# A change to a kernel

A Trainium2 kernel in raw Bass. Each change is traced through the code before it is run; then its result is given, and at the end why.

## The inputs

From the reference program:

~~~python
kernel_name = 'mk_perceiver_d1_seqx_r2_0fbcc1'
~~~

The reference program's inputs, by name, type and shape:

~~~text
x: float32 [1, 256, 512]
ctx_1024: float32 [1, 25088, 512]
L0_xattn_Wk: float32 [512, 512]
L0_xattn_Wv: float32 [512, 512]
L0_xattn_bv: float32 [512]
L0_xattn_Wq: float32 [512, 512]
L0_xattn_bq: float32 [512]
L0_xattn_Wo: float32 [512, 512]
L0_xattn_bo: float32 [512]
L0_attn_W1: float32 [512, 512]
L0_attn_W2: float32 [512, 512]
L0_attn_bias: float32 [512]
L0_attn_embeddings_table: float32 [21, 512]
L0_ffn_router_w: float32 [8, 512]
L0_ffn_expert_bias: float32 [8]
L0_ffn_w1: float32 [8, 1024, 512]
L0_ffn_w3: float32 [8, 1024, 512]
L0_ffn_w2: float32 [8, 512, 1024]
L0_ffn_sw1: float32 [2, 1024, 512]
L0_ffn_sw3: float32 [2, 1024, 512]
L0_ffn_sw2: float32 [2, 512, 1024]
~~~

## The kernel

This version passes the check below. Parts that the changes do not touch are left out, as marked.

~~~python
from contextlib import ExitStack
import math
import concourse.bass as bass
from concourse import mybir
P = 128
F32 = mybir.dt.float32
F16 = mybir.dt.float16
U32 = mybir.dt.uint32
ALU = mybir.AluOpType
ACT = mybir.ActivationFunctionType
AX = mybir.AxisListType
D = 512
DC = D // P
TOK = 256
TB = TOK // P
# ... lines 16 to 21 left out
FIRST = 9
TAPS = 21
SPLIT_TAP = 5
PE_TAPS = [(3, j) for j in range(1, TAPS)] + [(2, j) for j in range(SPLIT_TAP, TAPS)]
PAIRED = 18
LATER = range(PAIRED, TAPS)
# ... lines 28 to 31 left out
NE = 8
NS = 2
NX = NS + NE
ND = NS + 2
NC = NX - ND
CAPS = [2 * ((2 * TOK // (r + 1) + 1) // 2) for r in range(NE - NC, NE)]
WIDE = max(CAPS)
OFFS = [sum(CAPS[:r]) for r in range(NC + 1)]
HID = 1024
HB = HID // P
HH = HID // 2
PIECE = 2048
PIECES = 3 * 4096 // PIECE
RING = 2 * PIECES + 2
SEQ = [0, 1, 9, 2, 8, 3, 7, 4, 6, 5]
# ... lines 47 to 53 stand in the diff
          6: {0: [(7, 2)], 2: [(7, 3)], 7: [(7, 4)]},
          7: {0: [(7, 5)], 2: [(8, 0)], 3: [(8, 1)], 4: [(8, 2)], 5: [(8, 3)], 6: [(8, 4)], 7: [(8, 5)]},
          8: {0: [(9, 0)], 2: [(9, 1)], 4: [(9, 2)], 5: [(9, 3)], 7: [(9, 4)]},
          9: {4: [(9, 5)]}}
SC = 1.0 / math.sqrt(D)
LN_P = 12 * math.log(2.0)
WSC = 64.0
EPS = 1e-5
def need(eng, sem, count):
    if not (isinstance(count, int) and count <= 0):
        eng.wait_ge(sem, count)
def perceiver_kernel(nc, x, ctx_nat, ctx_t, wmats, bq, bv, bo, bias, table, router, ebias, wexp, out):
    with ExitStack() as keep:
        def sb(name, shape, dt, stack=keep):
            return stack.enter_context(nc.sbuf_tensor(name, shape, dt))
        def sem(name):
            return keep.enter_context(nc.semaphore(name))
        ident = sb("ident", [P, P], F32)
        mid_rows = ExitStack()
        x1 = sb("x1", [P, TB, D], F32, mid_rows)
        bo_b = sb("bo_b", [P, D], F32, mid_rows)
        bias_b = sb("bias_b", [P, D], F32, mid_rows)
# ... lines 76 to 78 left out
        ebias_b = sb("ebias_b", [P, NE], F32)
        bq_sb = sb("bq_sb", [P, DC], F32)
        bv_sb = sb("bv_sb", [P, DC], F32)
        table_sb = sb("table_sb", [P, DC, TAPS], F32)
        router_sb = sb("router_sb", [P, DC, NE], F32)
# ... lines 84 to 98 left out
        ones16 = sb("ones16", [P, P], F16)
# ... lines 100 to 108 left out
        comb = sb("comb", [P, TB, NX], F32)
# ... lines 110 to 122 left out
        placeT = sb("placeT", [P, NC + 1, TOK], F16)
# ... lines 124 to 127 left out
        yh = sb("yh", [P, 2, D], F16)
        yl = sb("yl", [P, 2, D], F16)
# ... lines 130 to 145 left out
        land = sb("land", [P, DC // 2, D], F32, att)
# ... lines 147 to 156 left out
        xpad = sb("xpad", [P, DC, TAPS - 1 + TOK], F32, memory)
        memory.close()
        wraw4 = sb("wraw4", [P, PIECE], F32)
        memory_end = sb("memory_end", [P, DC * (TAPS - 1 + 2 * TOK) - PIECE], F32)
        t2 = sb("t2", [P, DC, TOK], F32)
        macc = sb("macc", [P, TB, D], F32)
        xTh = sb("xTh", [P, DC, TOK], F16)
        xTl = sb("xTl", [P, DC, TOK], F16)
        mid = ExitStack()
        t1h = sb("t1h", [P, DC, TOK], F16, mid)
        t1l = sb("t1l", [P, DC, TOK], F16, mid)
        xph = sb("xph", [P, DC, TAPS - 1 + TOK], F16, mid)
        xpl = sb("xpl", [P, DC, TAPS - 1 + TOK], F16, mid)
        mid.close()
        sil = sb("sil", [P, 2, TOK], F32)
        hf = sb("hf", [P, 4, TOK], F32)
        hh = sb("hh", [P, 4, TOK], F16)
        hl = sb("hl", [P, 4, TOK], F16)
        mid_end = sb("mid_end", [P, 2 * (TAPS - 1) * DC // 2], F32)
        wl = sb("wl", [P, 2, PIECES, PIECE], F16)
        xn = prob[:, :, 0:D]
        x_sb = rawN[:, 1, 4:6, :]
# ... lines 179 to 185 stand in the diff
        def cols(bank):
            return ps[:, bank:bank + 2, :].rearrange("p a (b t) -> p (a b) t", t=TOK)
        def square(m):
            parts = wts[:, m].rearrange("p c n -> p (c n)").bitcast(F16).rearrange("p (s c n) -> p s c n", s=2, n=D)
            return parts[:, 0], parts[:, 1]
        landing = [wraw[:, k] for k in range(4)] + [wraw4[:], wraw5[:]]
        tokens = [TOK if col < ND else CAPS[col - ND] for col in SEQ]
        gathers = [e for e in range(NX) if SEQ[e] >= ND]
        turn_of = {e: k for k, e in enumerate(gathers)}
        def spans(e):
            return [(q * P, min(tokens[e], q * P + P)) for q in range((tokens[e] + P - 1) // P)]
        def slab(n):
            n %= RING
            if n < 2 * PIECES:
                return wh[:, n // PIECES, n % PIECES], wl[:, n // PIECES, n % PIECES]
# ... lines 201 to 206 stand in the diff
            return [t[:, (c % 2) * HID + b * P:(c % 2) * HID + (b + 1) * P] for t in slab(PIECES * e + 2 * m + c // 2)]
        def w2(e, b):
            return [t[:, (b % 4) * D:(b % 4 + 1) * D] for t in slab(PIECES * e + 4 + b // 4)]
        s_x = [sem(f"s_x{b}") for b in range(TB)]
        s_wq = [sem(f"s_wq{i}") for i in range(2)]
        s_again = sem("s_again")
# ... lines 213 to 218 left out
        s_small = sem("s_small")
# ... lines 220 to 224 left out
        s_xph = sem("s_xph")
        s_xpl = sem("s_xpl")
        s_x3 = sem("s_x3")
# ... lines 228 to 234 stand in the diff
        s_iota = sem("s_iota")
        s_init = sem("s_init")
        s_dve = sem("s_dve")
        s_stats = sem("s_stats")
        s_mean = sem("s_mean")
        s_var = sem("s_var")
        s_std = sem("s_std")
        s_norm = sem("s_norm")
# ... lines 243 to 249 stand in the diff
        s_qh = sem("s_qh")
        s_ql = sem("s_ql")
        s_hiT = sem("s_hiT")
# ... lines 253 to 279 left out
        s_placed = sem("s_placed")
# ... lines 281 to 283 left out
        s_yh = sem("s_yh")
        s_yl = sem("s_yl")
        s_cs = sem("s_cs")
# ... lines 287 to 294 left out
        s_h2 = sem("s_h2")
        s_Y = sem("s_Y")
        s_macc = sem("s_macc")
        s_out = sem("s_out")
        PAIR_TILES = [(0, 2), (2, 4), (4, 6), (6, 7)]
        tok_view = lambda a: a.rearrange("o (b p) d -> p (o b) d", p=P)
        block = keep.enter_context(nc.Block())
        @block.sync
        def _(sp):
            sp.dma_start(x_sb[:, 0], tok_view(x)[:, 0]).then_inc(s_x[0], 16)
            sp.dma_start(wts[:, 0, 0:2], wmats[0][:, 0:2]).then_inc(s_wq[0], 16)
            sp.dma_start(wts[:, 1], wmats[1]).then_inc(s_wk, 16)
            def load_t(g, slot):
                sp.dma_start(rawT[:, slot], ctx_t[g]).then_inc(s_rawT[slot], 16)
            def load_n(g, slot):
                sp.dma_start(rawN[:, slot], ctx_nat[g]).then_inc(s_rawN[slot], 16)
            def split_t(count):
                sp.wait_ge(s_hiT, 4 * count)
                sp.wait_ge(s_loT, 4 * count)
            def split_n(count):
                sp.wait_ge(s_hiN, 4 * count)
                sp.wait_ge(s_loN, 4 * count)
# ... lines 317 to 324 stand in the diff
                need(sp, s_sql, k)
                c = 2 * (k % 2)
                sp.dma_start(land[:], wmats[2 + k // 2][:, c:c + 2]).then_inc(s_land, 16)
            def turn(n, b):
                sp.wait_ge(s_ph, 2 * n + b + 1)
                need(sp, s_PV, 2 * n + b - 1)
                sp.dma_start_transpose(pTh[:, :, b * P:(b + 1) * P], ph[:, b]).then_inc(s_pT[b], 16)
                sp.wait_ge(s_pl, 2 * n + b + 1)
                sp.dma_start_transpose(pTl[:, :, b * P:(b + 1) * P], pl[:, b]).then_inc(s_pT[b], 16)
            def window(n, par, more_t=True, more_n=True, square=None):
# ... lines 335 to 341 left out
                if square is not None:
# ... lines 343 to 346 left out
            sp.wait_ge(s_qh, 2)
            sp.wait_ge(s_ql, 2)
            load_n(1, 1)
            turn(0, 0)
            for n in range(1, NG):
                if n == FIRST:
                    sp.dma_start(x1[:], tok_view(x)).then_inc(s_again, 16)
                window(n, n % 2, more_t=(n < NG - 2), more_n=(n < NG - 1), square=n - 1 if n < FIRST else None)
            turn(NG - 1, 1)
            def load_piece(expert, k):
                sp.dma_start(landing[k], wexp[expert, :, k * PIECE:(k + 1) * PIECE]).then_inc(s_wraw[k], 16)
# ... lines 358 to 361 left out
            sp.wait_ge(s_xpl, 2)
            sp.wait_ge(s_htl, DC)
            load_piece(0, 4)
            sp.wait_ge(s_norm, 3 * TB)
            load_piece(0, 5)
            for k in range(PIECES):
                sp.wait_ge(s_wlo, k + 1)
                load_piece(1, k)
            sp.wait_ge(s_order, 1)
            for e in range(NS, NX):
                r = SEQ[e] - NS
                routed = sp.value_load(order[0:1, r:r + 1], min_val=0, max_val=NE - 1)
# ... lines 374 to 383 stand in the diff
            pool.wait_ge(s_ident, 1)
            nc.gpsimd.affine_select(out=ident[:], in_=ident[:], compare_op=ALU.not_equal, fill=1.0, base=0,
                                    pattern=[[-1, P]], channel_multiplier=1).then_inc(s_ident, 1)
            nc.gpsimd.iota(iota8[:], pattern=[[1, NE]], base=0, channel_multiplier=0,
                           allow_small_or_imprecise_dtypes=True).then_inc(s_iota, 1)
            nc.gpsimd.memset(comb[:, :, 0:NS], 1.0 / (WSC * WSC)).then_inc(s_iota, 1)
            nc.gpsimd.iota(iota_s[:], pattern=[[1, WIDE]], base=0, channel_multiplier=0,
                           allow_small_or_imprecise_dtypes=True).then_inc(s_iota, 1)
            nc.gpsimd.memset(ones16[:], 1.0).then_inc(s_iota, 1)
            pool.wait_ge(s_iota, 4)
            nc.gpsimd.affine_select(out=before16[:], in_=ones16[:], compare_op=ALU.is_gt, fill=0.0, base=0,
                                    pattern=[[1, P]], channel_multiplier=-1).then_inc(s_iota, 1)
# ... lines 396 to 412 stand in the diff
                    pool.wait_ge(s_diag, 3 * n)
                nc.gpsimd.tensor_scalar(dtap[:], ident[:], table_sb[:, c, j:j + 1], WSC, ALU.mult, ALU.mult)\
                    .then_inc(s_diag, 1)
                pool.wait_ge(s_diag, 3 * n + 1)
# ... lines 417 to 424 stand in the diff
                act.wait_ge(s_var, m + 1)
                nc.scalar.activation(std[:, m % TB:m % TB + 1], var_e[:, m % TB:m % TB + 1], ACT.Sqrt)\
                    .then_inc(s_std, 1)
            def hi_t(g, par, c):
                nc.scalar.activation(cTh[:, par, c], rawT[:, par, c], ACT.Copy).then_inc(s_hiT, 1)
            def hi_n(par, j):
                a, b = PAIR_TILES[j]
                nc.scalar.activation(cNh[:, par, a:b], rawN[:, par, a:b], ACT.Copy).then_inc(s_hiN, 1)
            def landed(sems, g, par):
                act.wait_ge(sems[par], (g - par) * 8 + 16)
            def softmax(n, par, b):
                act.wait_ge(s_ref, 4 * n + 2 * b + 2)
                need(act, s_acc, 2 * n + b - 3)
                nc.scalar.activation(alpha[:, par, b:b + 1], dm[:, par, b:b + 1], ACT.Exp, scale=SC).then_inc(s_alpha, 1)
                scores = psS[:, 2 * b:2 * b + 2, 0:HALF]
                need(act, s_pT[b], 32 * n)
                nc.scalar.activation(ph[:, b].rearrange("p (h k) -> p h k", h=2), scores, ACT.Exp,
                                     bias=nb[:, par, b:b + 1], scale=SC).then_inc(s_ph, 1)
                need(act, s_pl, 2 * n + b - 1)
                nc.scalar.activation(prob[:, b].rearrange("p (h k) -> p h k", h=2), scores, ACT.Exp,
                                     bias=nb[:, par, b:b + 1], scale=SC,
                                     accum_out=rs[:, par, b:b + 1]).then_inc(s_exp, 1)
            act.dma_start(x_sb[:, 1], tok_view(x)[:, 1]).then_inc(s_x[1], 16)
# ... lines 448 to 452 left out
            nc.scalar.activation(xnT[:, 2:4], cols(4)[:, 2:4], ACT.Copy).then_inc(s_eva, 1)
# ... lines 454 to 459 left out
            for h in range(2):
                act.wait_ge(s_pe, 3 + h)
                for c in (2 * h, 2 * h + 1):
                    nc.scalar.activation(qph[:, c], cols(6)[:, c], ACT.Identity, bias=bq_sb[:, c:c + 1]).then_inc(s_qph, 1)
# ... lines 464 to 478 left out
            def square_hi(k):
# ... lines 480 to 483 left out
                nc.scalar.activation(square(k // 2)[0][:, c:c + 2], land[:], ACT.Copy, scale=WSC).then_inc(s_sqh, 1)
            def window(n, par, more_t=True, square=None):
                for b in range(TB):
# ... lines 487 to 492 left out
                    if b == 0:
                        landed(s_rawN, n, par)
                        need(act, s_PV, 2 * n - 2)
# ... lines 496 to 498 left out
                if square is not None:
                    square_hi(square)
            for n in range(1, FIRST):
                window(n, n % 2, square=n - 1)
# ... lines 503 to 510 stand in the diff
                f, j = divmod(n - RING, PIECES)
                if n >= RING:
                    act.wait_ge(s_H if j < 4 else s_h2, HB * f + (4 if j == 4 else HB))
                act.wait_ge(s_wraw[k], 16 * e + 16)
                nc.scalar.activation(slab(n)[0], landing[k], ACT.Copy, scale=WSC).then_inc(s_whi, 1)
            act.wait_ge(s_PV, 2 * NG)
            split_hi(0, 0)
            for h in range(2):
                act.wait_ge(s_pe, 7 + h)
                nc.scalar.activation(t1h[:, 2 * h:2 * h + 2], cols(0)[:, 2 * h:2 * h + 2], ACT.Copy).then_inc(s_eva, 1)
            split_hi(0, 1)
            split_hi(0, 2)
            for c in range(DC):
                act.wait_ge(s_pe, 9 + c // 2)
                nc.scalar.activation(xph[:, c, TAPS - 1:], cols(2)[:, c], ACT.Identity, bias=bv_sb[:, c:c + 1],
                                     scale=1.0 / WSC).then_inc(s_zh, 1)
# ... lines 527 to 530 left out
            nc.scalar.activation(xph[:, 2:4, TAPS - 1:], cols(0)[:, 2:4], ACT.Copy).then_inc(s_xph, 1)
            nc.scalar.activation(xpad[:, 2:4, TAPS - 1:], cols(0)[:, 2:4], ACT.Copy).then_inc(s_x3, 1)
            act.wait_ge(s_ev, 6)
            nc.scalar.activation(xph[:, 0:2, TAPS - 1:], xpad[:, 0:2, TAPS - 1:], ACT.Copy).then_inc(s_xph, 1)
            act.wait_ge(s_pe, 15)
            nc.scalar.activation(t1h[:, 3], ps[:, 6, 0:TOK], ACT.Copy, scale=1.0 / WSC).then_inc(s_hth, 1)
            act.wait_ge(s_zero, SUMMED[0])
            nc.scalar.activation(t1h[:, 0], t1[:, 0], ACT.Copy).then_inc(s_hth, 1)
            act.wait_ge(s_zero, len(DVE_TAPS) + 1)
            nc.scalar.activation(t1h[:, 2], t1[:, 2], ACT.Copy).then_inc(s_hth, 1)
            act.wait_ge(s_zero, len(DVE_TAPS) + 2)
            nc.scalar.activation(t1h[:, 1], t1[:, 1], ACT.Copy).then_inc(s_hth, 1)
            root(4)
            root(5)
            for h in range(2):
                act.wait_ge(s_pe, 19 + h)
                nc.scalar.activation(xTh[:, 2 * h:2 * h + 2], cols(6)[:, 2 * h:2 * h + 2], ACT.Copy).then_inc(s_xh, 1)
# ... lines 548 to 554 left out
            def hidden_hi(i):
# ... lines 556 to 558 left out
                nc.scalar.activation(hh[:, slot, 0:n], hf[:, slot, 0:n], ACT.Copy).then_inc(s_hh, 1)
# ... lines 560 to 573 left out
            def rows_hi(e):
                g = turn_of[e]
                act.wait_ge(s_h2, HB * e + HB)
                need(act, s_cs, TB * g)
                for q, (lo, hi) in enumerate(spans(e)):
                    last = nc.scalar.activation(yh[0:hi - lo, q], ps[0:hi - lo, 4 + q, :], ACT.Copy, scale=1.0 / WSC)
                last.then_inc(s_yh, 1)
            for e in range(NX):
                for b in range(HB):
                    i = HB * e + b
                    silu(i, b % 4, tokens[e])
                    if i > 0:
                        hidden_hi(i - 1)
                    if b == 2 and e - 1 in turn_of:
                        rows_hi(e - 1)
# ... lines 589 to 591 left out
                    if (e, b) == (0, 2):
                        nc.scalar.activation(xnh[:], acc[:], ACT.Copy).then_inc(s_xnh, 1)
                    if e + 1 in turn_of:
                        if b == (7 if e == 1 else 3):
                            gathered_rows(e + 1, 0)
                        elif b == 4 and tokens[e + 1] > P:
                            gathered_rows(e + 1, 1)
                    ahead, at = divmod(i + 1, HB)
                    for f, k in SPLITS.get(ahead, {}).get(at, []):
# ... lines 601 to 607 stand in the diff
            steps = [0]
            def done(ins):
                steps[0] += 1
                ins.then_inc(s_dve, 1)
                dve.wait_ge(s_dve, steps[0])
            def norm(m, src, dst, make):
                made = [0] * TB
                for b in range(TB):
# ... lines 616 to 621 left out
                    if b == 0:
                        need(dve, s_dve, made[0])
# ... lines 624 to 626 left out
                need(dve, s_dve, made[1])
                V.bn_stats(stats[:, 1], src[:, 1]).then_inc(s_stats, 1)
                dve.wait_ge(s_mean, m + 1)
                V.tensor_scalar(var_e[:, 0:1], mv[:, 0, 1:2], EPS, None, ALU.add).then_inc(s_var, 1)
# ... lines 631 to 633 left out
                V.tensor_scalar(var_e[:, 1:2], mv[:, 1, 1:2], EPS, None, ALU.add).then_inc(s_var, 1)
                for b in range(TB):
                    dve.wait_ge(s_std, m + b + 1)
                    done(V.reciprocal(rstd[:, b:b + 1], std[:, b:b + 1]))
                    V.tensor_scalar(dst[:, b], src[:, b], mv[:, b, 0:1], rstd[:, b:b + 1],
                                    ALU.subtract, ALU.mult).then_inc(s_norm, 1)
            def lo_t(g, par, c):
                dve.wait_ge(s_hiT, 4 * g + c + 1)
                V.tensor_tensor(cTl[:, par, c], rawT[:, par, c], cTh[:, par, c], ALU.subtract).then_inc(s_loT, 1)
            def lo_n(g, par, j):
                a, b = PAIR_TILES[j]
                dve.wait_ge(s_hiN, 4 * g + j + 1)
                V.tensor_tensor(cNl[:, par, a:b], rawN[:, par, a:b], cNh[:, par, a:b], ALU.subtract).then_inc(s_loN, 1)
# ... lines 647 to 657 left out
            def prob_lo(n, b):
                dve.wait_ge(s_exp, 2 * n + b + 1)
                V.tensor_tensor(pl[:, b], prob[:, b], ph[:, b], ALU.subtract).then_inc(s_pl, 1)
            def accumulate(n, par, b, final=False):
# ... lines 662 to 664 left out
                V.scalar_tensor_tensor(den[:, b:b + 1], den[:, b:b + 1], alpha[:, par, b:b + 1],
                                       rs[:, par, b:b + 1], ALU.mult, ALU.add).then_inc(s_den, 1)
# ... lines 667 to 671 left out
                V.scalar_tensor_tensor(acc[:, b], acc[:, b], alpha[:, par, b:b + 1], psO[:, b],
                                       ALU.mult, ALU.add).then_inc(s_acc, 1)
                if final:
                    dve.wait_ge(s_acc, h + 1)
                    V.tensor_scalar(acc[:, b], acc[:, b], rden[:, b:b + 1], None, ALU.mult).then_inc(s_ev, 1)
# ... lines 677 to 683 left out
            for h in range(2):
                dve.wait_ge(s_wkh, h + 1)
                V.scalar_tensor_tensor(wkl[:, 2 * h:2 * h + 2], wts[:, 1, 2 * h:2 * h + 2], WSC, wkh[:, 2 * h:2 * h + 2],
                                       ALU.mult, ALU.subtract).then_inc(s_wkl, 1)
# ... lines 688 to 694 left out
            for h in range(2):
                dve.wait_ge(s_qh, h + 1)
                V.scalar_tensor_tensor(qTl[:, 2 * h:2 * h + 2], cols(4)[:, 2 * h:2 * h + 2], 1.0 / WSC,
                                       qTh[:, 2 * h:2 * h + 2], ALU.mult, ALU.subtract).then_inc(s_ql, 1)
# ... lines 699 to 710 left out
            def square_lo(k):
# ... lines 712 to 714 left out
                V.scalar_tensor_tensor(lo[:, c:c + 2].rearrange("p c n -> p (c n)"), land[:].rearrange("p c n -> p (c n)"),
                                       WSC, hi[:, c:c + 2].rearrange("p c n -> p (c n)"), ALU.mult, ALU.subtract)\
                    .then_inc(s_sql, 1)
            def window(n, par, more_t=True, square=None, first=False):
                for b in range(TB):
                    if b == 1:
                        accumulate(n - 1, 1 - par, 0)
                    elif not first:
# ... lines 723 to 730 left out
                if square is not None:
                    square_lo(square)
            for n in range(1, FIRST):
                window(n, n % 2, square=n - 1, first=(n == 1))
# ... lines 735 to 742 stand in the diff
                accumulate(NG - 1, 1, b, final=True)
            def split_lo(e, k, a=0, b=PIECE):
                n = PIECES * e + k
                dve.wait_ge(s_whi, n + 1)
                hi, lo = slab(n)
                last = V.scalar_tensor_tensor(lo[:, a:b], landing[k][:, a:b], WSC, hi[:, a:b], ALU.mult, ALU.subtract)
# ... lines 749 to 751 left out
            V.memset(xpad[:, :, 0:TAPS - 1], 0.0)
            V.memset(xph[:, :, 0:TAPS - 1], 0.0)
            V.memset(xpl[:, :, 0:TAPS - 1], 0.0).then_inc(s_zero, 1)
            for h in range(2):
                dve.wait_ge(s_eva, 2 + h)
                V.tensor_tensor(t1l[:, 2 * h:2 * h + 2], cols(0)[:, 2 * h:2 * h + 2], t1h[:, 2 * h:2 * h + 2],
                                ALU.subtract).then_inc(s_ev, 1)
            for k in range(2):
                split_lo(0, k)
            for c in range(DC):
                dve.wait_ge(s_zh, 2 * (c // 2) + 2)
                V.tensor_scalar(t2[:, c], cols(2)[:, c], 1.0 / WSC, bv_sb[:, c:c + 1], ALU.mult, ALU.add)\
                    .then_inc(s_x3d, 1)
                if c % 2 == 1:
# ... lines 766 to 772 stand in the diff
            norm(TB, x1, acc, attended)
            dve.wait_ge(s_pe, 13)
            V.tensor_copy(xpad[:, 0:2, TAPS - 1:], cols(0)[:, 0:2]).then_inc(s_ev, 1)
# ... lines 776 to 778 left out
            def tap(n):
                c, j = DVE_TAPS[n]
                source = xpad[:, c, TAPS - 1 - j:TAPS - 1 - j + TOK]
                weight = table_sb[:, c, j:j + 1]
                if j == 1:
                    if c == 2:
                        dve.wait_ge(s_x3, 1)
                    last = V.tensor_scalar(t1[:, c], source, weight, None, ALU.mult)
                else:
                    dve.wait_ge(s_zero, tap_done[c])
                    last = V.scalar_tensor_tensor(t1[:, c], source, weight, t1[:, c], ALU.mult, ALU.add)
# ... lines 790 to 803 left out
            for n, h in enumerate((1, 0)):
                dve.wait_ge(s_xph, n + 1)
                dve.wait_ge(s_x3, 1)
                V.tensor_tensor(xpl[:, 2 * h:2 * h + 2, TAPS - 1:], xpad[:, 2 * h:2 * h + 2, TAPS - 1:],
                                xph[:, 2 * h:2 * h + 2, TAPS - 1:], ALU.subtract).then_inc(s_xpl, 1)
# ... lines 809 to 822 left out
            V.scalar_tensor_tensor(t1[:, c], xpad[:, c, TAPS - 1 - j:TAPS - 1 - j + TOK], table_sb[:, c, j:j + 1],
                                   t1[:, c], ALU.mult, ALU.add).then_inc(s_zero, 1)
# ... lines 825 to 832 left out
            for h in range(2):
                dve.wait_ge(s_xh, h + 1)
                V.tensor_tensor(xTl[:, 2 * h:2 * h + 2], cols(6)[:, 2 * h:2 * h + 2], xTh[:, 2 * h:2 * h + 2],
                                ALU.subtract).then_inc(s_xl, 1)
# ... lines 837 to 839 left out
            def route_top():
# ... lines 841 to 847 left out
                V.tensor_tensor(pr[:, :, 0:1], top[:, :, 1:2], top[:, :, 0:1], ALU.subtract).then_inc(s_gap, 1)
# ... lines 849 to 852 left out
            def route_weights():
# ... lines 854 to 857 left out
                dve.wait_ge(s_iota, 2)
# ... lines 859 to 881 left out
            def route_mine():
                V.tensor_scalar(mine16[:], comb[:, :, ND:NX], 0.0, None, ALU.is_gt).then_inc(s_mine, 1)
                V.tensor_scalar(mine[:], comb[:, :, ND:NX], 0.0, None, ALU.is_gt).then_inc(s_mine, 1)
                dve.wait_ge(s_mine, 2)
                done(V.tensor_scalar(comb[:, :, ND:NX], comb[:, :, ND:NX], WSC, None, ALU.mult))
            def route_places():
                dve.wait_ge(s_slot, 1)
                done(V.tensor_copy(slot[:], ps[:, 6, 0:TB * NC].rearrange("p (b r) -> p b r", r=NC)))
                dve.wait_ge(s_iota, 3)
# ... lines 891 to 895 left out
            def route_places_t():
# ... lines 897 to 901 left out
                last.then_inc(s_placed, 1)
            def rows_lo():
                dve.wait_ge(s_xnh, 1)
                V.tensor_tensor(xnl[:], acc[:], xnh[:], ALU.subtract).then_inc(s_xnl, 1)
            routing = {(0, 1): route_top, (0, 2): route_weights, (0, 3): rows_lo, (0, 6): route_order,
# ... lines 907 to 912 left out
            def hidden_lo(i):
                slot, n = i % 4, tokens[i // HB]
                dve.wait_ge(s_hh, i + 1)
                V.tensor_tensor(hl[:, slot, 0:n], hf[:, slot, 0:n], hh[:, slot, 0:n], ALU.subtract).then_inc(s_hl, 1)
            def rows_lo_out(e):
                dve.wait_ge(s_yh, turn_of[e] + 1)
                for q, (lo, hi) in enumerate(spans(e)):
                    last = V.scalar_tensor_tensor(yl[0:hi - lo, q], ps[0:hi - lo, 4 + q, :], 1.0 / WSC,
                                                  yh[0:hi - lo, q], ALU.mult, ALU.subtract)
                last.then_inc(s_yl, 1)
            def combine(e):
                col = SEQ[e]
                for b in range(TB):
                    if e in turn_of:
                        dve.wait_ge(s_cs, TB * turn_of[e] + b + 1)
                        bank = 7 - b
                    elif b == 0:
                        dve.wait_ge(s_Y, e + 1 - sum(f < e for f in gathers))
                        bank = 4
                    else:
                        dve.wait_ge(s_h2, HB * e + HB)
                        bank = 5
                    need(dve, s_macc, TB * e)
                    V.scalar_tensor_tensor(macc[:, b], ps[:, bank, :], comb[:, b, col:col + 1], macc[:, b],
                                           ALU.mult, ALU.add).then_inc(s_macc, 1)
            for e in range(NX):
                for b in range(HB):
                    i = HB * e + b
                    product(i, b % 4, tokens[e])
                    if i > 0:
                        hidden_lo(i - 1)
                    if b == 2 and e > 0:
                        if e - 1 in turn_of:
                            rows_lo_out(e - 1)
                        else:
                            combine(e - 1)
                    if b == 6 and e - 1 in turn_of:
                        combine(e - 1)
                    if (e, b) in routing:
                        routing[e, b]()
# ... lines 953 to 960 stand in the diff
            def transpose_rows(bank, src, sem, count):
                for b in range(TB):
                    pe.wait_ge(sem, count + b + 1)
                    for c in range(DC):
                        last = nc.tensor.transpose(cols(bank)[:, c, b * P:(b + 1) * P], src[:, b, c * P:(c + 1) * P],
# ... lines 966 to 968 left out
            def project_q():
                for o, cs in ((0, (0, 1)), (2, (0, 1)), (0, (2, 3)), (1, range(DC)), (2, (2, 3)), (3, range(DC))):
                    for c in cs:
# ... lines 972 to 974 left out
                        last = mm(cols(6)[:, o], wts[:, 0, c, o * P:(o + 1) * P], xnT[:, c],
# ... lines 976 to 1003 left out
            def scores(n, par, b, first=False):
                for q, k in ((qTh, cTh), (qTh, cTl), (qTl, cTh)):
                    if first and k is cTl:
                        pe.wait_ge(s_loT, 4)
                    for c in range(DC):
                        if first and k is cTh and c % 2 == 0:
                            pe.wait_ge(s_qh if q is qTh else s_ql, c // 2 + 1)
# ... lines 1011 to 1027 left out
            def values(n, par, b):
                pe.wait_ge(s_hiN, 4 * n + 4)
                pe.wait_ge(s_loN, 4 * n + 4)
                need(pe, s_acc, 2 * n + b - 1)
                pe.wait_ge(s_pT[b], 32 * n + 32)
                for t in range(KT):
                    for p, k in ((pTh, cNh), (pTh, cNl), (pTl, cNh)):
                        last = mm(psO[:, b, :], p[:, t, b * P:(b + 1) * P], k[:, par, t],
                                  start=(t == 0 and p is pTh and k is cNh), stop=(t == KT - 1 and p is pTl))
# ... lines 1037 to 1047 left out
                window(2 * i + 1, 1)
                window(2 * i + 2, 0)
            window(NG - 3, 1)
            window(NG - 2, 0)
# ... lines 1052 to 1057 stand in the diff
                mm(out, lhs[0], rhs[1], start=False, stop=False)
                return mm(out, lhs[1], rhs[0], start=False, stop=final)
            pe.wait_ge(s_sql, 8)
            sq = [square(m) for m in range(4)]
            for o in range(DC):
                for w, x16 in ((0, t1h), (1, t1h), (0, t1l)):
                    for c in range(DC):
                        if o == 0 and w == 0 and c % 2 == 0:
                            if x16 is t1h:
# ... lines 1067 to 1069 left out
                        last = mm(cols(2)[:, o], sq[0][w][:, c, o * P:(o + 1) * P], x16[:, c],
                                  start=(c == 0 and w == 0 and x16 is t1h), stop=(c == DC - 1 and x16 is t1l))
                if o % 2 == 1:
                    last.then_inc(s_pe, 1)
            def rows(pair, c, b, pad=0):
# ... lines 1075 to 1103 stand in the diff
                pe.wait_ge(s_xph, n + 1)
                for b in range(TB):
                    for c in cs:
                        for p in range(2):
                            mm(ps[:, 2 + b, :], rows((xph, xpl), c, b, TAPS - 1)[0], of(2, c)[p],
                               start=False, stop=False)
            pe.wait_ge(s_xpl, 2)
            for b in range(TB):
                for c in range(DC):
                    mm(ps[:, 2 + b, :], rows((xph, xpl), c, b, TAPS - 1)[1], of(2, c)[0], start=False, stop=False)
            pe.wait_ge(s_diag, 3 * len(PE_TAPS))
            pe.wait_ge(s_zero, 1)
            for n, (c, j) in enumerate(PE_TAPS):
                final = n + 1 == len(PE_TAPS) or PE_TAPS[n + 1][0] != c
                last = parts(ps[:, {3: 6, 2: 7}[c], 0:TOK], (diagh[:, n], diagl[:, n]),
                             [t[:, c, TAPS - 1 - j:TAPS - 1 - j + TOK] for t in (xph, xpl)],
# ... lines 1120 to 1142 left out
            def lead():
                for m in range(2):
                    pe.wait_ge(s_whi, 2 * m + 2)
                    for b in range(2):
                        for w, xt in ((0, xTh), (0, xTl), (1, xTh)):
                            if b == 0 and w == 1:
                                pe.wait_ge(s_wlo, 2 * m + 2)
                            for c in range(DC):
                                if b == 0 and m == 0 and w == 0 and c % 2 == 0:
                                    pe.wait_ge(s_xh if xt is xTh else s_xl, c // 2 + 1)
# ... lines 1153 to 1156 left out
            def first(e, b):
                i, n = HB * e + b, tokens[e]
                if b == 0:
                    if e in turn_of:
                        pe.wait_ge(s_xgh, turn_of[e] + 1)
                        pe.wait_ge(s_xgl, turn_of[e] + 1)
                need(pe, s_h, i - 3)
                if e in turn_of:
                    xh, xl = [t[:, turn_of[e] % 2] for t in (xgh, xgl)]
                else:
                    xh, xl = xTh, xTl
                for m in range(2):
# ... lines 1169 to 1171 left out
                    for w, xt in ((0, xh), (1, xh), (0, xl)):
                        for c in range(DC):
                            last = mm(ps[:, b % 4, m * TOK:m * TOK + n], w13(e, m, c, b)[w], xt[:, c, 0:n],
                                      start=(c == 0 and w == 0 and xt is xh), stop=(c == DC - 1 and xt is xl))
                last.then_inc(s_H, 1)
            def second(e, b):
                i = HB * e + b
                if b % 4 == 0:
                    pe.wait_ge(s_whi, PIECES * e + 5 + b // 4)
                    pe.wait_ge(s_wlo, PIECES * e + 5 + b // 4)
                if b == 0:
# ... lines 1183 to 1191 stand in the diff
                                  start=(b == 0 and h is hh and w == 0), stop=(b == HB - 1 and h is hl))
                    if b == HB - 1 and q == 0 and e not in turn_of:
                        last.then_inc(s_Y, 1)
                last.then_inc(s_h2, 1)
            def count_rows():
                pe.wait_ge(s_chosen, 1)
                pe.wait_ge(s_iota, 6)
                for b in range(TB):
                    last = mm(ps[:, 6, 0:NE], ones16[:], chosen16[:, b], start=(b == 0), stop=(b == TB - 1))
                last.then_inc(s_load, 1)
            def number_rows():
                pe.wait_ge(s_mine, 1)
                mm(ps[:, 6, 0:NC], before16[:], mine16[:, 0], start=True, stop=True)
                mm(ps[:, 6, NC:2 * NC], ones16[:], mine16[:, 0], start=True, stop=False)
                mm(ps[:, 6, NC:2 * NC], before16[:], mine16[:, 1], start=False, stop=True).then_inc(s_slot, 1)
            def turn_places():
                pe.wait_ge(s_place, 1)
                for e in gathers:
                    r = SEQ[e] - ND
# ... lines 1211 to 1216 left out
            def gather(e, step):
                r, n = SEQ[e] - ND, tokens[e]
                if step == 0:
                    need(pe, s_macc, TB * (e - 2))
                    if turn_of[e] == 0:
                        pe.wait_ge(s_xnl, 1)
                        pe.wait_ge(s_place, 1)
                    else:
                        pe.wait_ge(s_placed, 1)
                else:
                    pe.wait_ge(s_xgh, turn_of[e] + 1)
# ... lines 1228 to 1230 left out
                    parts_of = [(6 + h, (xnh, xnl)[step], (2 * h, 2 * h + 1)) for h in range(2)]
                for bank, rows16, chunks in parts_of:
                    for k, c in enumerate(chunks):
                        for b in range(TB):
# ... lines 1235 to 1241 stand in the diff
                pe.wait_ge(s_placed, 1)
                pe.wait_ge(s_macc, TB * e)
                blocks = list(enumerate(spans(e)))
                for b in range(TB):
                    for t in (yh, yl):
                        for q, (lo, hi) in blocks:
                            last = mm(ps[:, 7 - b, :], placeT[0:hi - lo, r if q == 0 else NC, b * P:(b + 1) * P],
                                      t[0:hi - lo, q], start=(t is yh and q == 0),
                                      stop=(t is yl and q == len(blocks) - 1))
                    last.then_inc(s_cs, 1)
            def expert(e):
                for b in range(3, HB + 3):
                    if b < HB:
                        first(e, b)
                    elif e < NX - 1:
                        first(e + 1, b - HB)
                    if (e, b) in routing:
                        routing[e, b]()
                    if e + 1 in turn_of:
                        if b == (6 if e == 1 else 3):
                            gather(e + 1, 0)
                        elif b == 4 and tokens[e + 1] > P:
                            gather(e + 1, 1)
                    if b == 5 and e - 1 in turn_of:
                        if e + 1 in turn_of:
                            pe.wait_ge(s_xgl, turn_of[e + 1] + 1)
                        scatter(e - 1)
                    second(e, b - 3)
            lead()
            router_logits()
# ... lines 1272 to 1278 stand in the diff
    from concourse.bass_utils import run_bass_kernel_spmd
    a = {name: np.asarray(v) for name, v in inputs.items()}
    def chunks(w):
# ... lines 1282 to 1286 left out
    experts += [(a[f + "w1"][i], a[f + "w3"][i], a[f + "w2"][i]) for i in range(NE)]
    ctx = a["ctx_1024"].reshape(NG, P, KT, DC, P)
    arrays = {
        "x": a["x"],
        "ctx_nat": ctx.reshape(NG, P, KT, D),
# ... lines 1292 to 1295 left out
        "bv": a["L0_xattn_bv"].reshape(DC, P).T,
        "bo": a["L0_xattn_bo"],
        "bias": a["L0_attn_bias"],
        "table": chunks(a["L0_attn_embeddings_table"].T),
# ... lines 1300 to 1312 left out
~~~

## The check

Each version is built for the chip and then run in the instruction-level simulator with its race detector on. The run must end, and the outputs must be finite and agree with the reference within bounds. A version can fail by a data race, a semaphore race, a deadlock, NaN or inf, wrong values, a read of memory that it has not written, or a refusal by the build. The simulator fills memory that was never written with NaN and refuses most reads of bytes that still belong to an earlier tile.

## Change 1, to the kernel above

~~~diff
--- before.py
+++ after.py
@@ -47,7 +47,7 @@
 WIDE_AT = SEQ.index(ND)
 SPLITS = {0: {1: [(0, 5), (1, 0)], 3: [(1, 1)], 4: [(1, 2)], 5: [(1, 3)], 7: [(1, 4)]},
           1: {1: [(1, 5)], 2: [(2, 0)], 3: [(2, 1)], 4: [(2, 2)], 5: [(2, 3)], 6: [(2, 4), (2, 5)], 7: [(3, 0)]},
-          2: {1: [(3, 1)], 3: [(3, 2)], 4: [(3, 3)], 5: [(3, 4)], 7: [(3, 5)]},
+          2: {2: [(3, 1)], 3: [(3, 2)], 4: [(3, 3)], 5: [(3, 4)], 7: [(3, 5)]},
           3: {1: [(4, 0)], 2: [(4, 1)], 3: [(4, 2), (4, 3)], 4: [(4, 4), (4, 5)], 6: [(5, 0)]},
           4: {0: [(5, 1)], 3: [(5, 2)], 4: [(5, 3)], 5: [(5, 4)], 6: [(5, 5)], 7: [(6, 0)]},
           5: {0: [(6, 1)], 2: [(6, 2)], 3: [(6, 3)], 4: [(6, 4)], 5: [(6, 5), (7, 0)], 7: [(7, 1)]},
@@ -179,7 +179,7 @@
         xnT = rawN[:, 1, 0:2, :].rearrange("p a (b t) -> p (a b) t", t=TOK)
         qp16 = rawN[:, 1, 2:4, :].rearrange("p a n -> p (a n)").bitcast(F16).rearrange("p (s c t) -> p s c t", s=2, t=TOK)
         qph, qpl = qp16[:, 0], qp16[:, 1]
-        bias16 = bo_b[:].bitcast(F16)
+        rows16 = land[0:1].rearrange("p a n -> p (a n)").bitcast(F16).rearrange("p (r s n) -> p r s n", s=2, n=D)
         ps = keep.enter_context(nc.psum_tensor("ps", [P, 8, 512], F32))
         psS = ps[:, 0:4, :]
         psO = ps[:, 6:8, :]
@@ -201,6 +201,8 @@
             if n == 2 * PIECES:
                 return spare[:, 0], spare[:, 1]
             return spare[:, 2], t2[:].rearrange("p c t -> p (c t)").bitcast(F16)
+        def last_bank(h, b):
+            return 7 - b if h == 0 else b
         def turned(k):
             return ps[:, 6 + k // 4, (k % 4) * P:(k % 4 + 1) * P].bitcast(F16)
         def w13(e, m, c, b):
@@ -228,7 +230,8 @@
         s_x3d = sem("s_x3d")
         s_hth = sem("s_hth")
         s_htl = sem("s_htl")
-        s_row = sem("s_row")
+        s_rowh = sem("s_rowh")
+        s_rowl = sem("s_rowl")
         s_rawT = [sem(f"s_rawT{i}") for i in range(2)]
         s_rawN = [sem(f"s_rawN{i}") for i in range(2)]
         s_ident = sem("s_ident")
@@ -243,7 +246,6 @@
         s_pe = sem("s_pe")
         s_ev = sem("s_ev")
         s_eva = sem("s_eva")
-        s_res = sem("s_res")
         s_diag = sem("s_diag")
         s_xh = sem("s_xh")
         s_xl = sem("s_xl")
@@ -317,8 +319,8 @@
             load_t(0, 0)
             load_t(1, 1)
             load_n(0, 0)
-            small = [(bv_sb[:], bv), (table_sb[:], table), (router_sb[:], router), (bo_b[:], bo.partition_broadcast(P)),
-                     (bias_b[:], bias.partition_broadcast(P)), (ebias_b[:], ebias.partition_broadcast(P))]
+            small = [(bv_sb[:], bv), (table_sb[:], table), (router_sb[:], router), (bo_b[0:1], bo.partition_broadcast(1)),
+                     (bias_b[0:1], bias.partition_broadcast(1)), (ebias_b[:], ebias.partition_broadcast(P))]
             for dst, src in small:
                 sp.dma_start(dst, src).then_inc(s_small, 16)
             def load_square(k):
@@ -374,10 +376,12 @@
                 for k in range(PIECES):
                     sp.wait_ge(s_wlo, PIECES * e - PIECES + k + 1)
                     load_piece(routed + NS, k)
-            for b in range(TB):
-                sp.wait_ge(s_macc, TB * NX - TB + b + 1)
-                sp.dma_start(tok_view(out)[:, b, :], macc[:, b, :]).then_inc(s_out, 16)
-            sp.wait_ge(s_out, 16 * TB)
+            for h in range(2):
+                for b in range(TB):
+                    sp.wait_ge(s_macc, TB * NX - TB + TB * h + b + 1)
+                    sp.dma_start(tok_view(out)[:, b, h * TOK:(h + 1) * TOK], macc[:, b, h * TOK:(h + 1) * TOK])\
+                        .then_inc(s_out, 16)
+            sp.wait_ge(s_out, 16 * 2 * TB)
         @block.gpsimd
         def _(pool):
             nc.gpsimd.memset(ident[:], 0.0).then_inc(s_ident, 1)
@@ -396,17 +400,6 @@
             pool.wait_ge(s_ident, 2)
             nc.gpsimd.tensor_copy(ident16[:], ident[:]).then_inc(s_iota, 1)
             pool.wait_ge(s_small, 16 * 6)
-            def residual():
-                pool.wait_ge(s_again, 16)
-                for b in range(TB):
-                    nc.gpsimd.tensor_tensor(x1[:, b], x1[:, b], bo_b[:], ALU.add).then_inc(s_res, 1)
-                pool.wait_ge(s_res, TB)
-                nc.gpsimd.tensor_scalar(bias_b[0:1], bias_b[0:1], WSC, None, ALU.mult).then_inc(s_row, 1)
-                pool.wait_ge(s_row, 1)
-                nc.gpsimd.tensor_copy(bias16[0:1, 0:D], bias_b[0:1]).then_inc(s_row, 1)
-                pool.wait_ge(s_row, 2)
-                nc.gpsimd.tensor_tensor(bias16[0:1, D:2 * D], bias_b[0:1], bias16[0:1, 0:D], ALU.subtract)\
-                    .then_inc(s_row, 1)
             for n, (c, j) in enumerate(PE_TAPS):
                 pool.wait_ge(s_S, n + 1)
                 if n > 0:
@@ -417,8 +410,6 @@
                 nc.gpsimd.tensor_copy(diagh[:, n], dtap[:]).then_inc(s_diag, 1)
                 pool.wait_ge(s_diag, 3 * n + 2)
                 nc.gpsimd.tensor_tensor(diagl[:, n], dtap[:], diagh[:, n], ALU.subtract).then_inc(s_diag, 1)
-                if n == 2 * FIRST + 4:
-                    residual()
         @block.scalar
         def _(act):
             def root(m):
@@ -503,8 +494,14 @@
             with act.Fori(FIRST // 2, (NG - 4) // 2) as i:
                 window(2 * i + 1, 1)
                 window(2 * i + 2, 0)
+            def row_hi(r):
+                if r == 0:
+                    act.wait_ge(s_small, 16 * 6)
+                nc.scalar.activation(rows16[:, r, 0], (bo_b, bias_b)[r][0:1], ACT.Copy, scale=WSC).then_inc(s_rowh, 1)
             window(NG - 3, 1)
+            row_hi(0)
             window(NG - 2, 0)
+            row_hi(1)
             window(NG - 1, 1, more_t=False)
             def split_hi(e, k):
                 n = PIECES * e + k
@@ -601,7 +598,12 @@
                         if f > 0:
                             split_hi(f, k)
             hidden_hi(HB * NX - 1)
-            rows_hi(NX - 1)
+            need(act, s_cs, TB * turn_of[NX - 1])
+            for h in range(2):
+                act.wait_ge(s_Y if h == 0 else s_h2, ND + 1 if h == 0 else HB * NX)
+                nc.scalar.activation(yh[0:tokens[NX - 1], 0, h * TOK:(h + 1) * TOK],
+                                     ps[0:tokens[NX - 1], 4 + h, 0:TOK], ACT.Copy, scale=1.0 / WSC)\
+                    .then_inc(s_yh, 1)
         @block.vector
         def _(dve):
             V = nc.vector
@@ -735,8 +737,14 @@
             with dve.Fori(FIRST // 2, (NG - 4) // 2) as i:
                 window(2 * i + 1, 1)
                 window(2 * i + 2, 0)
+            def row_lo(r):
+                dve.wait_ge(s_rowh, r + 1)
+                V.scalar_tensor_tensor(rows16[:, r, 1], (bo_b, bias_b)[r][0:1], WSC, rows16[:, r, 0],
+                                       ALU.mult, ALU.subtract).then_inc(s_rowl, 1)
             window(NG - 3, 1)
+            row_lo(0)
             window(NG - 2, 0)
+            row_lo(1)
             window(NG - 1, 1, more_t=False)
             accumulate(NG - 2, 0, 1)
             for b in range(TB):
@@ -766,7 +774,7 @@
                     dve.wait_ge(s_x3d, c + 1)
                     V.tensor_tensor(xpl[:, c - 1:c + 1, TAPS - 1:], t2[:, c - 1:c + 1], xph[:, c - 1:c + 1, TAPS - 1:],
                                     ALU.subtract).then_inc(s_zl, 1)
-            dve.wait_ge(s_res, TB)
+            dve.wait_ge(s_again, 16)
             def attended(b):
                 dve.wait_ge(s_pe, 11 + b)
                 return V.scalar_tensor_tensor(x1[:, b], ps[:, 4 + b, :], 1.0 / WSC, x1[:, b], ALU.mult, ALU.add)
@@ -953,8 +961,18 @@
                     for f, k in SPLITS[e].get(b, []):
                         split_lo(f, k)
             hidden_lo(HB * NX - 1)
-            rows_lo_out(NX - 1)
-            combine(NX - 1)
+            for h in range(2):
+                n, half = tokens[NX - 1], slice(h * TOK, (h + 1) * TOK)
+                dve.wait_ge(s_yh, turn_of[NX - 1] + 1 + h)
+                V.scalar_tensor_tensor(yl[0:n, 0, half], ps[0:n, 4 + h, 0:TOK], 1.0 / WSC, yh[0:n, 0, half],
+                                       ALU.mult, ALU.subtract).then_inc(s_yl, 1)
+            for h in range(2):
+                half = slice(h * TOK, (h + 1) * TOK)
+                for b in range(TB):
+                    dve.wait_ge(s_cs, TB * (turn_of[NX - 1] + h) + b + 1)
+                    V.scalar_tensor_tensor(macc[:, b, half], ps[:, last_bank(h, b), 0:TOK],
+                                           comb[:, b, SEQ[NX - 1]:SEQ[NX - 1] + 1], macc[:, b, half],
+                                           ALU.mult, ALU.add).then_inc(s_macc, 1)
         @block.tensor
         def _(pe):
             mm = nc.tensor.matmul
@@ -1052,6 +1070,13 @@
             window(NG - 1, 1)
             for b in range(TB):
                 values(NG - 1, 1, b)
+            def row_ones(r, bank):
+                pe.wait_ge(s_iota, 4)
+                pe.wait_ge(s_rowl, r + 1)
+                for b in range(TB):
+                    for p in range(2):
+                        mm(ps[:, bank + b, :], ones16[0:1], rows16[:, r, p], start=(p == 0), stop=False)
+            row_ones(0, 4)
             transpose_rows(0, acc, s_ev, 1)
             def parts(out, lhs, rhs, first, final):
                 mm(out, lhs[0], rhs[0], start=first, stop=False)
@@ -1075,29 +1100,26 @@
                 return [t[:, c, pad + b * P:pad + (b + 1) * P] for t in pair]
             def of(m, c):
                 return [w[:, c] for w in sq[m]]
-            def hi_rows(bank, b, pair, m, c, pad, first):
+            def hi_rows(bank, b, pair, m, c, pad):
                 for p in range(2):
-                    mm(ps[:, bank, :], rows(pair, c, b, pad)[0], of(m, c)[p], start=(first and p == 0), stop=False)
+                    mm(ps[:, bank, :], rows(pair, c, b, pad)[0], of(m, c)[p], start=False, stop=False)
             def lo_rows(bank, b, pair, m, c, pad, final):
                 return mm(ps[:, bank, :], rows(pair, c, b, pad)[1], of(m, c)[0], start=False, stop=final)
             for c in range(DC):
                 pe.wait_ge(s_zh, c + 1)
-                hi_rows(4, 0, (xph, xpl), 1, c, TAPS - 1, c == 0)
+                hi_rows(4, 0, (xph, xpl), 1, c, TAPS - 1)
             for c in range(2):
-                hi_rows(5, 1, (xph, xpl), 1, c, TAPS - 1, c == 0)
+                hi_rows(5, 1, (xph, xpl), 1, c, TAPS - 1)
             for c in range(DC):
                 pe.wait_ge(s_zl, c // 2 + 1)
                 last = lo_rows(4, 0, (xph, xpl), 1, c, TAPS - 1, c == DC - 1)
             last.then_inc(s_pe, 1)
             for c in range(2, DC):
-                hi_rows(5, 1, (xph, xpl), 1, c, TAPS - 1, False)
+                hi_rows(5, 1, (xph, xpl), 1, c, TAPS - 1)
             for c in range(DC):
                 last = lo_rows(5, 1, (xph, xpl), 1, c, TAPS - 1, c == DC - 1)
             last.then_inc(s_pe, 1)
-            pe.wait_ge(s_row, 3)
-            for b in range(TB):
-                for p in range(2):
-                    mm(ps[:, 2 + b, :], ones16[0:1], bias16[0:1, p * D:(p + 1) * D], start=(p == 0), stop=False)
+            row_ones(1, 2)
             keep_warm(5, 7)
             transpose_rows(0, acc, s_norm, TB)
             for n, cs in enumerate(((2, 3), (0, 1))):
@@ -1183,9 +1205,19 @@
                     if e - 1 in turn_of:
                         pe.wait_ge(s_yl, turn_of[e - 1] + 1)
                     else:
-                        need(pe, s_macc, TB * e)
+                        need(pe, s_macc, TB * e - (tokens[e] <= P))
                 pe.wait_ge(s_hh, i + 1)
                 pe.wait_ge(s_hl, i + 1)
+                if e == NX - 1:
+                    for q in range(2):
+                        for h, w in ((hh, 0), (hh, 1), (hl, 0)):
+                            last = mm(ps[0:tokens[e], 4 + q, 0:TOK], h[:, b % 4, 0:tokens[e]],
+                                      w2(e, b)[w][:, q * TOK:(q + 1) * TOK],
+                                      start=(b == 0 and h is hh and w == 0), stop=(b == HB - 1 and h is hl))
+                        if b == HB - 1 and q == 0:
+                            last.then_inc(s_Y, 1)
+                    last.then_inc(s_h2, 1)
+                    return
                 for q, (lo, hi) in enumerate(spans(e)):
                     for h, w in ((hh, 0), (hh, 1), (hl, 0)):
                         last = mm(ps[0:hi - lo, 4 + q, :], h[:, b % 4, lo:hi], w2(e, b)[w],
@@ -1235,7 +1267,7 @@
                             last = mm(ps[:, bank, k * n:(k + 1) * n], rows16[:, b, c * P:(c + 1) * P],
                                       place[:, b, OFFS[r]:OFFS[r] + n], start=(b == 0), stop=(b == TB - 1))
                 last.then_inc(s_xg, 1)
-            routing = {(0, 4): count_rows, (1, 3): number_rows, (2, 4): turn_places}
+            routing = {(0, 5): count_rows, (1, 3): number_rows, (2, 4): turn_places}
             def scatter(e):
                 r = SEQ[e] - ND
                 pe.wait_ge(s_yl, turn_of[e] + 1)
@@ -1272,7 +1304,16 @@
             first(0, 2)
             for e in range(NX):
                 expert(e)
-            scatter(NX - 1)
+            pe.wait_ge(s_placed, 1)
+            pe.wait_ge(s_macc, TB * (NX - 1))
+            for h in range(2):
+                pe.wait_ge(s_yl, turn_of[NX - 1] + 1 + h)
+                for b in range(TB):
+                    for t in (yh, yl):
+                        last = mm(ps[:, last_bank(h, b), 0:TOK],
+                                  placeT[0:tokens[NX - 1], SEQ[NX - 1] - ND, b * P:(b + 1) * P],
+                                  t[0:tokens[NX - 1], 0, h * TOK:(h + 1) * TOK], start=(t is yh), stop=(t is yl))
+                    last.then_inc(s_cs, 1)
 def kernel(**inputs):
     import numpy as np
     import concourse.bacc as bacc
~~~

### Trace

1. Hunks in order.
 - `SPLITS[2]`: piece (3, 1) moves from b=1 to b=2.
 - `bias16` in `bo_b` is replaced by `rows16`, an F16 view of `land[0:1]`.
 - New `last_bank`. `s_row` becomes `s_rowh` and `s_rowl`; `s_res` goes.
 - The `bo` and `bias` DMAs fill one partition.
 - SP stores the output in four half-row pieces.
 - Pool loses `residual()`.
 - ACT gains `row_hi` and a halved last `yh`. DVE gains `row_lo`, waits `s_again`, and gets a halved tail.
 - PE gains `row_ones` on banks 4/5 and 2/3, and `hi_rows` no longer starts a group. `second` gets a branch for e=9 and a wait lowered by one. `count_rows` moves to (0, 5), and the final scatter is split.

2. Shapes of `rows16`. `land` is [P, 2, 512] F32, so 4096 bytes a partition. The F16 view has 2048 elements = 2 x 2 x 512. `rows16[:, r, 0]` is [1, 512], and `(bo_b, bias_b)[r][0:1]` is [1, 512]. All SBUF operands start at partition 0. The matmul with `ones16[0:1]` has K=1, M=128, N=512, one bank, fp32 out. All legal. Inside `gather`, `rows16` is a loop variable local to that function and does not disturb `row_ones`.

3. Are the rows filled before they are read? Six DMAs still add 16 each, and `act.wait_ge(s_small, 16 * 6)` is the full total, so every byte has landed. `row_lo` waits `s_rowh` r+1, and `row_ones` waits `s_rowl` r+1. `ones16` is the fourth `s_iota` increment; the fifth is issued only after `pool.wait_ge(s_iota, 4)`, so 4 is unambiguous.

4. May `row_hi` overwrite `land`? Squares 0 to 7 use it in windows 1 to 8. The last other reader is DVE `square_lo(7)`, before the DVE loop. ACT's `window(NG-3)` waits `s_ref` up to 4n+4, set by later DVE instructions. The Trainium skill's TensorE page says that DVE's queue is strict FIFO, so those increments stand behind that read. SP issues no ninth `land` DMA. Not a race on the printed lines.

5. Could `row_hi`/`row_lo` deadlock? ACT does `row_hi(0)` after its window NG-3, and DVE does `row_lo(0)` after its own. That is the placement of `square_hi`/`square_lo`. `row_hi` waits only for DMAs, so no cycle arises.

6. Does `rows16` survive until `row_ones(1, 2)`? `land` belongs to `att`, whose space is reused. Before that matmul ACT and DVE write slabs of expert 0, `t1h`, `xph`, `xpad` and `t2`. Which of them, if any, lies over `land` depends on lines 130 to 156, which are left out. It cannot be decided here and stays an open risk.

7. `row_ones(0, 4)`: p=0 starts bank 4, then bank 5. Between it and `hi_rows(4, ...)` the PE writes `cols(0)` (banks 0, 1) and `cols(2)` (banks 2, 3) in the printed lines. Later matmuls use start=False and cover the same 128 partitions, so they accumulate, and `lo_rows` stops each group. The sum holds 64·bo plus 64 times the projection. `attended` multiplies by 1/64 and adds `x1`, now plain x, giving x + bo + projection as before. Who waits for x1? `dve.wait_ge(s_again, 16)`, the DMA's full count; Pool no longer touches it.

8. `row_ones(1, 2)` starts banks 2/3. Their readers were ACT `xph` (s_zh 4) and DVE `t2`, which precedes `s_zl` 2 through `s_x3d`. PE waited both above. The bias is scaled by 64 as before.

9. Tokens by turn. `CAPS` = [170, 128, 102, 86, 74, 64]. Gathers are e = 2, 4, 6, 7, 8, 9 with turns 0 to 5. e=9 has column 5, r=1, 128 tokens, one span.

10. The lowered wait `TB * e - (tokens[e] <= P)`: for e=2 the value is 3, and the third increment is `combine(1)` b=0 reading bank 4, the only bank expert 2 writes. e=4 gives 7 and e=6 gives 11, alike. e=1 keeps 2. Is bank 5 then overwritten early by expert 3? In `expert(3)` at b=3, `gather(4, 0)` waits s_macc 4 ahead of `second(3, 0)`. For e=5, `gather(6, 0)` waits 8; for e=7, `gather(8, 0)` waits 12, covering `combine(5)`. Each bank 5 read is finished.

11. The last `second`: banks 4 and 5, columns 0:256. At b=0 it waits s_yl 5, so expert 8's bank 4 read is over; expert 7's bank 5 read is older (s_yl 4). s_Y gets 4 increments from e = 0, 1, 3, 5 and one more here, so ACT's `ND + 1` = 5 is met after bank 4 is complete. While ACT reads bank 4, PE may write bank 5, another bank. Half 1 waits s_h2 80 = 8·10, and the branch increments s_h2 every time.

12. ACT waits s_cs 10 before rewriting `yh`; five scatters give 10. s_yh goes 5, 6, 7; DVE waits 6 and 7, and writes `yl` after scatter 8 through that chain. DVE reads bank 4 only after ACT finished with it, bank 5 likewise. s_yl reaches 7; PE waits 6 and 7.

13. Final scatter: PE waits s_macc 18, the end of `combine(8)`, which freed banks 7 and 6. Half 1 uses banks 0 and 1. Their last readers are silu and product of i=76, 77; `second(9, 7)` waited s_hh 80, which follows them. s_cs goes 11, 12, 13, 14, and DVE waits exactly those.

14. The removed `need(dve, s_macc, TB * e)` guarded macc read-after-write on DVE. The VectorE page warns that DRAIN does not make that safe. Here PE's wait for s_macc 18 precedes s_cs 11, which DVE waits for. The halves are disjoint. s_macc ends at 22; SP waits 19 to 22 in (h, b) order, and s_out reaches 64.

15. `count_rows` at (0, 5): DVE's `route_order` at (0, 6) follows product 6, whose matmul PE issues after `count_rows`, so nothing circular. The (3, 1) split: n=19 waits s_h2 8, long met. ACT performs it after silu 17, DVE at (2, 2), and the order of pieces stays (3, 0), (3, 1), (3, 2) on both.

16. Weighing. No printed line shows a fault. The riskiest new access is `land` as row storage: its overwrite is closed by the `s_ref` waits, while its survival until `row_ones(1, 2)` rests on hidden allocation lines. The riskiest removed wait is closed by `pe.wait_ge(s_macc, TB * (NX - 1))` together with `s_cs`. The forecast is a pass; if it fails, a race or wrong values from `land`'s space would be the likeliest form.

Verdict before the run: it passes the check (chance of passing: 82 in 100).

### Result

The version passed the check. It also gave the right result on a Trainium2 chip.

## Why change 1 passed

A near version failed with a data race:

~~~text
RaceCondition: Single-core race (core 0)
READ(ones16) without proper synchronization with prior op WRITE(ones16) which is Pool instruction #11, but this READ is only synchronized with Pool instructions through #7.
Prior Instruction I-938 :  PL Memset out=[dt.float16@ones16_set:[[128, 128], [1, 128]]] mode=Const constant=15360  update:S[s_iota]++1
Current Instruction I-4984 :  PE Matmult wait:S[s_rowl]>=1 out=[dt.float32@ps_set+2048:[[4096, 128], [1, 512]]] in=[dt.float16@land_set:[[2048, 1], [1, 512]], dt.float16@ones16_set:[[128, 1], [1, 128]]] start_tensor_calc=True stop_tensor_calc=False tile_size=(32, 128) tile_position=(0, 0) 
~~~

From that version to this one:

~~~diff
--- before.py
+++ after.py
@@ -1072,4 +1072,5 @@
                 values(NG - 1, 1, b)
             def row_ones(r, bank):
+                pe.wait_ge(s_iota, 4)
                 pe.wait_ge(s_rowl, r + 1)
                 for b in range(TB):
~~~

The new first bias matmul, `mm(ps[:, bank + b, :], ones16[0:1], rows16[:, r, p], ...)`, reads two buffers with different writers. `rows16` comes from DVE, after ACT, and `pe.wait_ge(s_rowl, r + 1)` covers it. `ones16` comes from a Pool memset, and nothing in the `s_rowl` chain waits for that memset: `row_hi` waits on DMAs and `row_lo` on `s_rowh`.

The near version lacked only `pe.wait_ge(s_iota, 4)`. Its message names exactly this pair: the Pool memset of `ones16_set`, which updates `s_iota`, against the PE matmul waiting `S[s_rowl]>=1`. PE was synchronized with Pool only through #7, while the memset is #11.

The memset is the fourth `s_iota` increment, and the fifth is issued only behind `pool.wait_ge(s_iota, 4)`, so reaching 4 means that all four writes have completed. In the kernel before the change, `pe.wait_ge(s_row, 3)` stood before the bias matmuls. Those increments came from Pool instructions behind that same wait, so it covered `ones16` too. Removing `residual()` removed that cover.

The rule, from the code and the message: a wait orders only what its increments follow. The architecture page agrees that engines synchronize only through semaphores.

The trace in hindsight. The forecast was right. Step 3 decided it: it names the fourth `s_iota` increment as the `ones16` write and shows that 4 cannot be met early. It did not note that the removed `s_row` wait used to give this order. The recount agrees: CAPS 170, 128, 102, 86, 74, 64; lowered waits 3, 7, 11; `s_macc` 18 to 22; `s_cs` 11 to 14; `s_out` 64. Step 6 rested on left-out allocation lines; the passing run settles for the simulator that the rows in `land` survive until `row_ones(1, 2)`, and the chip gave the right result. Step 4 partly relies on left-out window lines.

To carry over. When a change moves work off an engine and drops its semaphore, check every operand of each consumer, constants such as `ones16` included, for a remaining wait that its writer's increment feeds.
